# Label-weight layout for the last layer's aggregation projection: host packing of the d0–d3 slots and the operand that reads them

A Trainium2 kernel in raw Bass, reviewed for correctness before it was run.

## The reference

~~~python
import numpy as np
import jax
import jax.numpy as jnp
def _softmax(x, axis=-1):
    return jax.nn.softmax(x, axis=axis)
def _gelu(x):
    return jax.nn.gelu(x, approximate=True)
def _silu(x):
    return jax.nn.silu(x)
def _sigmoid(x):
    return jax.nn.sigmoid(x)
def _layernorm(x, axis=-1, eps=1e-05):
    m = jnp.mean(x, axis=axis, keepdims=True)
    v = jnp.var(x, axis=axis, keepdims=True)
    return (x - m) / jnp.sqrt(v + eps)
def _scatter_add(tgt, idx, src, axis=0):
    return tgt.at[idx].add(src)
def _segment_sum(src, seg, n):
    return jax.ops.segment_sum(src, seg, n)
kernel_name = 'mk_adj_seq_d4_adj_r2_8ef9cc'
def setup_inputs(seed: int=0):
    np.random.seed(seed)
    _w = jnp.asarray
    def _rec_inputs():
        import jax
        import jax.numpy as jnp
        _gk = jax.random.key(seed)
        x = -0.0002928 + 1 * jax.random.normal(jax.random.fold_in(_gk, 1), (64, 128, 256), jnp.float32)
        _a = jax.random.bernoulli(jax.random.fold_in(_gk, 2), 0.125, (64, 128, 128))
        adj = _a.astype(jnp.int32)
        return (x, adj)
    x, adj = _rec_inputs()
    def _L0_gnn_setup():
        import jax, jax.numpy as jnp
        import numpy as np
        HIDDEN = 256
        NHEADS = 8
        ALPHA = 0.1
        NUM_HOP = 4
        MASK_VAL = -16384.0
        LN_EPS = 1e-05
        key = jax.random.key(seed)
        ks = jax.random.split(key, 10)
        B, N, H = (8, 512, HIDDEN)
        s = 1.0 / np.sqrt(H)
        x = jax.random.normal(ks[0], (B, N, H), dtype=jnp.float32)
        adj = jax.random.randint(ks[1], (B, N, N), 0, 2, dtype=jnp.int32)
        Wq = jax.random.uniform(ks[2], (H, H), jnp.float32, -s, s)
        bq = jax.random.uniform(ks[3], (H,), jnp.float32, -s, s)
        Wk = jax.random.uniform(ks[4], (H, H), jnp.float32, -s, s)
        bk = jax.random.uniform(ks[5], (H,), jnp.float32, -s, s)
        Wv = jax.random.uniform(ks[6], (H, H), jnp.float32, -s, s)
        bv = jax.random.uniform(ks[7], (H,), jnp.float32, -s, s)
        gamma = jnp.ones((H,), jnp.float32)
        beta = jnp.zeros((H,), jnp.float32)
        return {'x': x, 'adj': adj, 'Wq': Wq, 'bq': bq, 'Wk': Wk, 'bk': bk, 'Wv': Wv, 'bv': bv, 'gamma': gamma, 'beta': beta}
    _L0_gnn_all = _L0_gnn_setup()
    _L0_gnn_in = {k: v for k, v in _L0_gnn_all.items() if k in ('Wq', 'bq', 'Wk', 'bk', 'Wv', 'bv', 'gamma', 'beta')}
    del _L0_gnn_all
    def _L1_gnn_setup():
        import jax, jax.numpy as jnp
        import numpy as np
        import math
        D = 256
        B, L = (8, 1024)
        EPS = 1e-05
        def layer_norm(y, gamma, beta):
            mu = jnp.mean(y, axis=-1, keepdims=True)
            var = jnp.mean(jnp.square(y - mu), axis=-1, keepdims=True)
            return (y - mu) * jax.lax.rsqrt(var + EPS) * gamma + beta
        key = jax.random.key(seed)
        ks = jax.random.split(key, 8)
        s = 1.0 / math.sqrt(D)
        x = jax.random.normal(ks[0], (B, L, D), dtype=jnp.float32)
        adj = jax.random.randint(ks[1], (B, L, L), 0, 2, dtype=jnp.int32)
        Wq = jax.random.normal(ks[2], (D, D), dtype=jnp.float32) * s
        Wk = jax.random.normal(ks[3], (D, D), dtype=jnp.float32) * s
        Wv = jax.random.normal(ks[4], (D, D), dtype=jnp.float32) * s
        Wo = jax.random.normal(ks[5], (D, D), dtype=jnp.float32) * s
        bo = jnp.zeros((D,), dtype=jnp.float32)
        gamma = jnp.ones((D,), dtype=jnp.float32)
        beta = jnp.zeros((D,), dtype=jnp.float32)
        return {'x': x, 'adj': adj, 'Wq': Wq, 'Wk': Wk, 'Wv': Wv, 'Wo': Wo, 'bo': bo, 'gamma': gamma, 'beta': beta}
    _L1_gnn_all = _L1_gnn_setup()
    _L1_gnn_in = {k: v for k, v in _L1_gnn_all.items() if k in ('Wq', 'Wk', 'Wv', 'Wo', 'bo', 'gamma', 'beta')}
    del _L1_gnn_all
    def _L2_gnn_setup():
        import jax, jax.numpy as jnp
        import numpy as np
        B, N, D, H = (4, 1024, 256, 8)
        HD = D // H
        EPS = 1e-05
        key = jax.random.key(seed)
        ks = jax.random.split(key, 12)
        x = jax.random.normal(ks[0], (B, N, D), dtype=jnp.float32)
        adj = jax.random.randint(ks[1], (B, N, N), 0, 2, dtype=jnp.int32)
        adj = jnp.maximum(adj, jnp.eye(N, dtype=jnp.int32)[None, :, :])
        s = 1.0 / np.sqrt(D)
        Wq = jax.random.uniform(ks[2], (D, D), jnp.float32, -s, s)
        bq = jnp.zeros((D,), jnp.float32)
        Wk = jax.random.uniform(ks[3], (D, D), jnp.float32, -s, s)
        bk = jnp.zeros((D,), jnp.float32)
        Wv = jax.random.uniform(ks[4], (D, D), jnp.float32, -s, s)
        bv = jnp.zeros((D,), jnp.float32)
        Wo = jax.random.uniform(ks[5], (D, D), jnp.float32, -s, s)
        bo = jnp.zeros((D,), jnp.float32)
        gamma = jnp.ones((D,), jnp.float32)
        beta = jnp.zeros((D,), jnp.float32)
        return {'x': x, 'adj': adj, 'Wq': Wq, 'bq': bq, 'Wk': Wk, 'bk': bk, 'Wv': Wv, 'bv': bv, 'Wo': Wo, 'bo': bo, 'gamma': gamma, 'beta': beta}
    _L2_gnn_all = _L2_gnn_setup()
    _L2_gnn_in = {k: v for k, v in _L2_gnn_all.items() if k in ('Wq', 'bq', 'Wk', 'bk', 'Wv', 'bv', 'Wo', 'bo', 'gamma', 'beta')}
    del _L2_gnn_all
    def _L3_gnn_setup():
        import jax, jax.numpy as jnp
        import numpy as np
        B, N, H, D = (8, 512, 256, 4)
        EPS = 1e-08
        LN_EPS = 1e-05
        def _linear(x, W, b):
            return x @ W.T + b
        key = jax.random.key(seed)
        ks = jax.random.split(key, 20)
        inp = {'adj': jax.random.randint(ks[0], (B, N, N), 0, D + 1, dtype=jnp.int32), 'relative_pos': jax.random.randint(ks[1], (B, N, N), 0, 16, dtype=jnp.int32), 'hid': jax.random.normal(ks[2], (B, N, H), dtype=jnp.float32), 'Wd': jax.random.normal(ks[3], (H, D * H), dtype=jnp.float32) * (1.0 / np.sqrt(D * H)), 'bd': jnp.zeros((H,), jnp.float32)}
        s = 1.0 / np.sqrt(H)
        for i, nm in enumerate(['ri', 'rh', 'zi', 'zh', 'ni', 'nh']):
            inp['W' + nm] = jax.random.normal(ks[4 + i], (H, H), dtype=jnp.float32) * s
            inp['b' + nm] = jnp.zeros((H,), jnp.float32)
        inp['gamma'] = jnp.ones((H,), jnp.float32)
        inp['beta'] = jnp.zeros((H,), jnp.float32)
        return inp
    _L3_gnn_all = _L3_gnn_setup()
    _L3_gnn_in = {k: v for k, v in _L3_gnn_all.items() if k in ('Wd', 'bd', 'Wri', 'bri', 'Wrh', 'brh', 'Wzi', 'bzi', 'Wzh', 'bzh', 'Wni', 'bni', 'Wnh', 'bnh', 'gamma', 'beta')}
    del _L3_gnn_all
    return {'x': x, 'adj': adj, 'L0_gnn_Wq': _L0_gnn_in['Wq'], 'L0_gnn_bq': _L0_gnn_in['bq'], 'L0_gnn_Wk': _L0_gnn_in['Wk'], 'L0_gnn_bk': _L0_gnn_in['bk'], 'L0_gnn_Wv': _L0_gnn_in['Wv'], 'L0_gnn_bv': _L0_gnn_in['bv'], 'L0_gnn_gamma': _L0_gnn_in['gamma'], 'L0_gnn_beta': _L0_gnn_in['beta'], 'L1_gnn_Wq': _L1_gnn_in['Wq'], 'L1_gnn_Wk': _L1_gnn_in['Wk'], 'L1_gnn_Wv': _L1_gnn_in['Wv'], 'L1_gnn_Wo': _L1_gnn_in['Wo'], 'L1_gnn_bo': _L1_gnn_in['bo'], 'L1_gnn_gamma': _L1_gnn_in['gamma'], 'L1_gnn_beta': _L1_gnn_in['beta'], 'L2_gnn_Wq': _L2_gnn_in['Wq'], 'L2_gnn_bq': _L2_gnn_in['bq'], 'L2_gnn_Wk': _L2_gnn_in['Wk'], 'L2_gnn_bk': _L2_gnn_in['bk'], 'L2_gnn_Wv': _L2_gnn_in['Wv'], 'L2_gnn_bv': _L2_gnn_in['bv'], 'L2_gnn_Wo': _L2_gnn_in['Wo'], 'L2_gnn_bo': _L2_gnn_in['bo'], 'L2_gnn_gamma': _L2_gnn_in['gamma'], 'L2_gnn_beta': _L2_gnn_in['beta'], 'L3_gnn_Wd': _L3_gnn_in['Wd'], 'L3_gnn_bd': _L3_gnn_in['bd'], 'L3_gnn_Wri': _L3_gnn_in['Wri'], 'L3_gnn_bri': _L3_gnn_in['bri'], 'L3_gnn_Wrh': _L3_gnn_in['Wrh'], 'L3_gnn_brh': _L3_gnn_in['brh'], 'L3_gnn_Wzi': _L3_gnn_in['Wzi'], 'L3_gnn_bzi': _L3_gnn_in['bzi'], 'L3_gnn_Wzh': _L3_gnn_in['Wzh'], 'L3_gnn_bzh': _L3_gnn_in['bzh'], 'L3_gnn_Wni': _L3_gnn_in['Wni'], 'L3_gnn_bni': _L3_gnn_in['bni'], 'L3_gnn_Wnh': _L3_gnn_in['Wnh'], 'L3_gnn_bnh': _L3_gnn_in['bnh'], 'L3_gnn_gamma': _L3_gnn_in['gamma'], 'L3_gnn_beta': _L3_gnn_in['beta']}
def reference(x, adj, L0_gnn_Wq, L0_gnn_bq, L0_gnn_Wk, L0_gnn_bk, L0_gnn_Wv, L0_gnn_bv, L0_gnn_gamma, L0_gnn_beta, L1_gnn_Wq, L1_gnn_Wk, L1_gnn_Wv, L1_gnn_Wo, L1_gnn_bo, L1_gnn_gamma, L1_gnn_beta, L2_gnn_Wq, L2_gnn_bq, L2_gnn_Wk, L2_gnn_bk, L2_gnn_Wv, L2_gnn_bv, L2_gnn_Wo, L2_gnn_bo, L2_gnn_gamma, L2_gnn_beta, L3_gnn_Wd, L3_gnn_bd, L3_gnn_Wri, L3_gnn_bri, L3_gnn_Wrh, L3_gnn_brh, L3_gnn_Wzi, L3_gnn_bzi, L3_gnn_Wzh, L3_gnn_bzh, L3_gnn_Wni, L3_gnn_bni, L3_gnn_Wnh, L3_gnn_bnh, L3_gnn_gamma, L3_gnn_beta):
    import jax
    import jax.numpy as jnp
    def _L0_gnn_ref(x, adj, Wq, bq, Wk, bk, Wv, bv, gamma, beta):
        import jax, jax.numpy as jnp
        import numpy as np
        HIDDEN = 256
        NHEADS = 8
        ALPHA = 0.1
        NUM_HOP = 4
        MASK_VAL = -16384.0
        LN_EPS = 1e-05
        B, N, H = x.shape
        u = H // NHEADS
        q = x @ Wq.T + bq
        k = x @ Wk.T + bk
        v = x @ Wv.T + bv
        qh = q.reshape(B, N, NHEADS, u).transpose(0, 2, 1, 3)
        kh = k.reshape(B, N, NHEADS, u).transpose(0, 2, 1, 3)
        vh = v.reshape(B, N, NHEADS, u).transpose(0, 2, 1, 3)
        scores = jnp.einsum('bhnd,bhmd->bhnm', qh, kh)
        mask = (adj == 0)[:, None, :, :]
        scores = jnp.where(mask, MASK_VAL, scores)
        pros = jax.nn.softmax(scores, axis=-1)
        z_init = vh
        z = z_init
        for _ in range(NUM_HOP):
            z = (1.0 - ALPHA) * jnp.einsum('bhnm,bhmd->bhnd', pros, z) + ALPHA * z_init
        h_prime = z.transpose(0, 2, 1, 3).reshape(B, N, H)
        y = x + h_prime
        mu = jnp.mean(y, axis=-1, keepdims=True)
        var = jnp.mean((y - mu) ** 2, axis=-1, keepdims=True)
        return (y - mu) / jnp.sqrt(var + LN_EPS) * gamma + beta
    def _L1_gnn_ref(x, adj, Wq, Wk, Wv, Wo, bo, gamma, beta):
        import jax, jax.numpy as jnp
        import numpy as np
        import math
        D = 256
        B, L = (8, 1024)
        EPS = 1e-05
        def layer_norm(y, gamma, beta):
            mu = jnp.mean(y, axis=-1, keepdims=True)
            var = jnp.mean(jnp.square(y - mu), axis=-1, keepdims=True)
            return (y - mu) * jax.lax.rsqrt(var + EPS) * gamma + beta
        d_out = Wq.shape[1]
        scale = 1.0 / math.sqrt(d_out)
        Q = x @ Wq
        K = x @ Wk
        V = x @ Wv
        sc = jnp.einsum('bld,bmd->blm', Q, K) * scale
        mask = adj == 0
        sc = jnp.where(mask, -jnp.inf, sc)
        all_inf = jnp.all(mask, axis=-1, keepdims=True)
        sc = jnp.where(all_inf, 0.0, sc)
        w = jax.nn.softmax(sc, axis=-1)
        out = jnp.einsum('blm,bmd->bld', w, V)
        y = x + out @ Wo + bo
        return layer_norm(y, gamma, beta)
    def _L2_gnn_ref(x, adj, Wq, bq, Wk, bk, Wv, bv, Wo, bo, gamma, beta):
        import jax, jax.numpy as jnp
        import numpy as np
        B, N, D, H = (4, 1024, 256, 8)
        HD = D // H
        EPS = 1e-05
        b, n, d = x.shape
        scale = 1.0 / np.sqrt(HD).astype(np.float32)
        q = (x @ Wq + bq).reshape(b, n, H, HD)
        k = (x @ Wk + bk).reshape(b, n, H, HD)
        v = (x @ Wv + bv).reshape(b, n, H, HD)
        scores = jnp.einsum('bnhd,bmhd->bhnm', q, k) * scale
        mask = (adj == 0)[:, None, :, :]
        scores = jnp.where(mask, jnp.float32(-jnp.inf), scores)
        attn = jax.nn.softmax(scores, axis=-1)
        h = jnp.einsum('bhnm,bmhd->bnhd', attn, v).reshape(b, n, d)
        h = h @ Wo + bo
        y = h + x
        mu = jnp.mean(y, axis=-1, keepdims=True)
        var = jnp.mean(jnp.square(y - mu), axis=-1, keepdims=True)
        return (y - mu) * jax.lax.rsqrt(var + EPS) * gamma + beta
    def _L3_gnn_ref(adj, relative_pos, hid, Wd, bd, Wri, bri, Wrh, brh, Wzi, bzi, Wzh, bzh, Wni, bni, Wnh, bnh, gamma, beta):
        import jax, jax.numpy as jnp
        import numpy as np
        B, N, H, D = (8, 512, 256, 4)
        EPS = 1e-08
        LN_EPS = 1e-05
        def _linear(x, W, b):
            return x @ W.T + b
        dt = hid.dtype
        labels = jnp.arange(1, D + 1, dtype=adj.dtype)
        mask = (adj[None] == labels[:, None, None, None]).astype(dt)
        weight = mask / (jnp.sum(mask, axis=-1, keepdims=True) + EPS)
        agg = jnp.einsum('dbmn,bnh->bmdh', weight, hid).reshape(hid.shape[0], hid.shape[1], D * H)
        out = jax.nn.relu(_linear(agg, Wd, bd))
        r = jax.nn.sigmoid(_linear(out, Wri, bri) + _linear(hid, Wrh, brh))
        z = jax.nn.sigmoid(_linear(out, Wzi, bzi) + _linear(hid, Wzh, bzh))
        n = jnp.tanh(_linear(out, Wni, bni) + r * _linear(hid, Wnh, bnh))
        out = (1.0 - z) * n + z * hid
        mu = jnp.mean(out, axis=-1, keepdims=True)
        var = jnp.var(out, axis=-1, keepdims=True)
        return (out - mu) / jnp.sqrt(var + LN_EPS) * gamma + beta
    x = _L0_gnn_ref(x, adj, L0_gnn_Wq, L0_gnn_bq, L0_gnn_Wk, L0_gnn_bk, L0_gnn_Wv, L0_gnn_bv, L0_gnn_gamma, L0_gnn_beta)
    x = _L1_gnn_ref(x, adj, L1_gnn_Wq, L1_gnn_Wk, L1_gnn_Wv, L1_gnn_Wo, L1_gnn_bo, L1_gnn_gamma, L1_gnn_beta)
    x = _L2_gnn_ref(x, adj, L2_gnn_Wq, L2_gnn_bq, L2_gnn_Wk, L2_gnn_bk, L2_gnn_Wv, L2_gnn_bv, L2_gnn_Wo, L2_gnn_bo, L2_gnn_gamma, L2_gnn_beta)
    x = _L3_gnn_ref(adj, adj, x, L3_gnn_Wd, L3_gnn_bd, L3_gnn_Wri, L3_gnn_bri, L3_gnn_Wrh, L3_gnn_brh, L3_gnn_Wzi, L3_gnn_bzi, L3_gnn_Wzh, L3_gnn_bzh, L3_gnn_Wni, L3_gnn_bni, L3_gnn_Wnh, L3_gnn_bnh, L3_gnn_gamma, L3_gnn_beta)
    return x
_drawn_inputs = setup_inputs
def setup_inputs(seed=0):
    import zlib
    import numpy as np
    out = dict(_drawn_inputs(seed))
    spreads = {'L0_gnn_gamma': (1.0, 0.2),
     'L0_gnn_beta': (0.0, 0.1),
     'L1_gnn_bo': (0.0, 0.1),
     'L1_gnn_gamma': (1.0, 0.2),
     'L1_gnn_beta': (0.0, 0.1),
     'L2_gnn_bq': (0.0, 0.8),
     'L2_gnn_bk': (0.0, 0.8),
     'L2_gnn_bv': (0.0, 0.1),
     'L2_gnn_bo': (0.0, 0.1),
     'L2_gnn_gamma': (1.0, 0.2),
     'L2_gnn_beta': (0.0, 0.1),
     'L3_gnn_bd': (0.0, 0.1),
     'L3_gnn_bri': (0.0, 0.657),
     'L3_gnn_brh': (0.0, 0.677),
     'L3_gnn_bzi': (0.0, 0.1),
     'L3_gnn_bzh': (0.0, 0.1),
     'L3_gnn_bni': (0.0, 0.1),
     'L3_gnn_bnh': (0.0, 0.1),
     'L3_gnn_gamma': (1.0, 0.2),
     'L3_gnn_beta': (0.0, 0.1)}
    factors = {'L0_gnn_bq': 5.099, 'L0_gnn_bk': 8.0, 'L3_gnn_Wri': 2.967}
    for name, (base, spread) in spreads.items():
        noise = np.random.default_rng([zlib.crc32(name.encode()), seed]).standard_normal(out[name].shape)
        drawn = base * np.exp(spread * noise) if base else spread * noise
        out[name] = jnp.asarray(drawn.astype(out[name].dtype))
    for name, factor in factors.items():
        out[name] = (out[name] * factor).astype(out[name].dtype)
    return out
~~~

## The kernel before

This version passed the check below.

Parts that the change does not touch are left out, as marked.

~~~python
from contextlib import ExitStack
import numpy as np
import concourse.bass as bass
from concourse import mybir
P = 128
GRAPHS = 64
D = 256
NC = D // P
HEADS = 8
HD = D // HEADS
HC = P // HD
LABELS = 4
G = 2
ROUNDS = GRAPHS // G
GN = G * P
LN_EPS = 1e-5
DEG_EPS = 1e-8
ALPHA = 0.1
HOPS = 4
ALU = mybir.AluOpType
ACT = mybir.ActivationFunctionType
AX_X = mybir.AxisListType.X
# ... lines 23 to 26 left out
GROUPS = [["k0"], ["q0"], ["v0"], ["q2", "k2", "v2", "d0"], ["d1", "d2", "d3", "ri"], ["zi", "ni", "rh", "zh"],
          ["nh", "wo2"]]
LOADED = [n for names in GROUPS for n in names]
SLOT = {n: i for i, n in enumerate(LOADED + ["g1", "vo1"])}
SPLIT = {"k0": 1, "q0": 2, "v0": 3, "g1": 4, "vo1": 5, "3": 6, "4": 7, "5": 8, "6": 9}
COLS = ["bq0", "bk0", "bq2", "bk2", "bd", "bri", "brh", "bzi", "bzh", "bni", "bnh",
        "gamma0", "beta0", "gamma1", "beta1", "gamma2", "beta2"]
COL = {n: NC * i for i, n in enumerate(COLS)}
SCALED = ["r", "z", "nh", "q2"]
SCOL = {n: NC * i for i, n in enumerate(SCALED)}
ROWS = ["bv0", "gamma0", "beta0", "gamma1", "beta1", "gamma3", "beta3", "bv2"]
ROW = {n: i for i, n in enumerate(ROWS)}
ROWS_ONCE = ["bo1", "bo2"]
SB = G * NC
IDLE = {("p0", 0, 0): 10, ("n1", 0, 0): 12, ("g1", 0, 0): 10, ("p0", 2, 1): 17, ("p1", 0, 0): 9,
# ... lines 42 to 45 left out
ORDER = {
# ... lines 47 to 76 left out
def table(engine):
    steps = []
    for token in " ".join(ORDER[engine]).split():
        name, _, lag = token.partition("@")
        step, _, part = name.partition(".")
        steps.append((step, int(part or 0), int(lag or 0)))
    return steps
APART = 2
EXTRA = {"s02": APART}
HEADS2 = [2, 3, 0, 1]
LAST_LAG = max(lag + EXTRA.get(step, 0) for engine in ORDER for step, _, lag in table(engine))
# ... lines 88 to 93 left out
def exists(it):
    return 0 <= it < ROUNDS
def starts(it):
    return it == 0
class Signal:
    def __init__(self, sem, per_pair):
        self.sem, self.per_pair = sem, per_pair
    def at(self, it, k):
        return it * self.per_pair + k
def wait(eng, signal, it, k):
    eng.wait_ge(signal.sem, signal.at(it, k))
# ... lines 105 to 107 left out
def gnn_program(nc, x, xt, adj, adjt, weights, l1_weights, cols, rows, out):
    ctx = ExitStack()
    with ctx:
        def sb(name, shape, dt=F32):
            return ctx.enter_context(nc.sbuf_tensor(name, shape, dt))
        def sem(name):
            return ctx.enter_context(nc.semaphore(name))
        def signal(name, per_pair):
            return Signal(sem(name), per_pair)
        def over(tensor, name, shape, dt, skip=0):
            return nc.alloc_sbuf_tensor_at(name, shape, dt, offset=nc.lookup_mloc(tensor).addr + skip)
        ident = sb("ident", [P, P])
        w_hi = sb("w_hi", [P, len(SLOT), NC, D], F32R)
        w_lo = sb("w_lo", [P, len(SLOT), NC, D], F32R)
        col = sb("col", [P, NC * len(COLS)])
        scol = sb("scol", [P, NC * len(SCALED)])
# ... lines 124 to 152 left out
        adjT3 = sb("adjT3", [P, G, P], I32)
        wT = [sb(f"wT_{u}", [P, G, LABELS, P], F32R) for u in range(2)]
        sb("gap_1", [P, 16])
        xw = sb("xw", [P, 8 * D])
# ... lines 157 to 160 left out
        nT = sb("nT", [P, NC, GN])
        wT_b = sb("wT_b", [P, G, LABELS, P], BF16)
        ones = sb("ones", [P, 2], BF16)
        degree, rcnt = sb("degree", [P, G, LABELS]), sb("rcnt", [P, G, LABELS])
        y = [sb(f"y{L}", [P, G, D]) for L in range(4)]
        xn = [sb(f"xn{L}", [P, G, D]) for L in range(2)]
# ... lines 167 to 184 left out
        STAGE = [(0, 0), (0, 1), (0, 2), (2, 0), (0, 0), (1, 0), (2, 0)]
        L1_STAGE = 1
        A0, B0, C0, X1, A2, B2, A3, B3 = (ctx.enter_context(nc.psum_tensor(f"bank_{n}", [P, 512], F32))
                                          for n in ("A0", "B0", "C0", "X1", "A2", "B2", "A3", "B3"))
        AB0, AB2, BA3 = (A0, B0), (A2, B2), (B3, A3)
        xt_loaded, x_loaded, stored = signal("xt_loaded", 32), signal("x_loaded", 16), signal("stored", 16)
        adj_loaded = [signal(f"adj_loaded{L}", 16) for L in range(4)]
        x0_hi, x0_lo = signal("x0_hi", 1), signal("x0_lo", 1)
        absent_ready = signal("absent_ready", 1)
        proj0 = signal("proj0", 3)
        k0_ready, q0_ready, vn0_ready, xv_ready = (signal(n, 1) for n in ("k0_ready", "q0_ready", "vn0_ready",
                                                                          "xv_ready"))
        s02_ready = signal("s02_ready", 2)
        filled0, max0, exp0, r0_ready, e0_ready, p0_t, pt0_ready = (
            signal(n, k) for n, k in (("filled0", 4), ("max0", 4), ("exp0", 4), ("r0_ready", 4),
                                      ("e0_ready", 4), ("p0_t", 4), ("pt0_ready", 4)))
        o0, z0_ready, z0_back = (signal(n, G * HOPS) for n in ("o0", "z0_ready", "z0_back"))
        vz_ready = signal("vz_ready", G * (HOPS - 1))
        ne1_ready, proj1, q1_ready, vn1_ready = (signal(n, k) for n, k in (("ne1_ready", 1), ("proj1", 2),
                                                                          ("q1_ready", 1), ("vn1_ready", 1)))
        s1_ready, filled1, max1, exp1, r1_ready, e1_ready, p1_t, pt1_ready, o1 = (
            signal(n, 1) for n in ("s1_ready", "filled1", "max1", "exp1", "r1_ready", "e1_ready", "p1_t", "pt1_ready", "o1"))
        absent2_ready, proj2 = signal("absent2_ready", 1), signal("proj2", 3)
        k2_ready, q2_ready, v2_ready = (signal(f"{n}2_ready", 1) for n in "kqv")
        filled2, max2, exp2, r2_ready, e2_ready, p2_t, pt2_ready = (
            signal(n, k) for n, k in (("filled2", 4), ("max2", 4), ("exp2", 4), ("r2_ready", 4),
                                      ("e2_ready", 4), ("p2_t", 4), ("pt2_ready", 4)))
        o2, z2_hi, z2_lo, z2_back = (signal(n, G) for n in ("o2", "z2_hi", "z2_lo", "z2_back"))
        masked, wtb_ready, counted, guarded, rcnt_ready = (signal(n, 1) for n in ("masked", "wtb_ready", "counted",
                                                                                  "guarded", "rcnt_ready"))
        labelled, xw_hi_ready, xw_lo_ready, agg_t = (signal(n, SB) for n in ("labelled", "xw_hi_ready", "xw_lo_ready",
                                                                             "agg_t"))
        first_sum, summed_up = signal("first_sum", G), signal("summed_up", G * (LABELS - 1))
        out_t, out32, o_hi, o_lo = (signal(n, 1) for n in ("out_t", "out32", "o_hi", "o_lo"))
        nh_t, nh_ready, r_t, r_ready, ni_t, z_t, z_ready = (
            signal(n, 1) for n in ("nh_t", "nh_ready", "r_t", "r_ready", "ni_t", "z_t", "z_ready"))
        gated, summed, n_ready, mix_a, mix_b, mixed, mixed_t = (
            signal(n, 1) for n in ("gated", "summed", "n_ready", "mix_a", "mix_b", "mixed", "mixed_t"))
        y_sum = [signal(f"y_sum{L}", (G, 1, G)[L]) for L in range(3)]
        stats_ready, mv_ready, var_ready, rstd_ready, nrm_ready = (
            [signal(f"{n}{L}", 1) for L in range(4)] for n in ("stats_ready", "mv_ready", "var_ready", "rstd_ready",
                                                               "nrm_ready"))
        n_t, xhi_ready, xt32, xlo_ready = ([None] + [signal(f"{n}{L}", 1) for L in (1, 2, 3)]
                                           for n in ("n_t", "xhi_ready", "xt32", "xlo_ready"))
        scaled, xn_ready = ([signal(f"{n}{L}", 1) for L in (0, 1, 3)] for n in ("scaled", "xn_ready"))
        w_loaded = [sem(f"w_loaded_{j}") for j in range(len(GROUPS))]
        l1_loaded, l1_prod, w_read, w_split = (sem(n) for n in ("l1_loaded", "l1_prod", "w_read", "w_split"))
        col_loaded, row_loaded, row_once_loaded = (sem(n) for n in ("col_loaded", "row_loaded", "row_once_loaded"))
        eye, cleared, consts, pre, cols_made, rows_made = (sem(n) for n in ("eye", "cleared", "consts", "pre", "cols_made",
                                                                            "rows_made"))
        x_v = x.rearrange("(r g) n d -> r n g d", g=G)
        xt_v = xt.rearrange("(r g) (c p) n -> r p c g n", g=G, p=P)
        adj_v = adj.rearrange("(r g) n m -> r n g m", g=G)
        adjt_v = adjt.rearrange("(r g) m n -> r m g n", g=G)
        out_v = out.rearrange("(r g) n d -> r n g d", g=G)
        def rowc(name, n=G):
            return row[:, ROW[name]:ROW[name] + 1, :].to_broadcast([P, n, D])
        def colc(name, c):
            return col[:, COL[name] + c:COL[name] + c + 1]
        def scolc(name, c):
            return scol[:, SCOL[name] + c:SCOL[name] + c + 1]
        def flat(t):
            return t[:].rearrange("p a b -> p (a b)")
        def group(t, j):
            i = SLOT[GROUPS[j][0]]
            return t[:, i:i + len(GROUPS[j])].rearrange("p s c d -> p (s c d)")
        def staged(j):
            i, first = STAGE[j]
            return stage[i][:, first:first + len(GROUPS[j])]
        def slot(t, n):
            return t[:, SLOT[n]].rearrange("p c d -> p (c d)")
        L1_PROD = (("g1", float(D) ** -0.5, X1), ("vo1", 1.0, A2))
        block = ctx.enter_context(nc.Block())
        @block.sync
        def _(sp):
            def load_xt(r):
                for c in range(NC):
                    sp.dma_start(xt_in[:, c], xt_v[r][:, c]).then_inc(xt_loaded.sem, 16)
            def load_x(r):
                sp.dma_start(x_in[:], x_v[r]).then_inc(x_loaded.sem, 16)
            def load_adj(L, r):
                sp.dma_start((absent, adj1, absent2, adjT3)[L][:], (adjt_v if L == 3 else adj_v)[r]).then_inc(adj_loaded[L].sem, 16)
            def load_weights(j):
                i = SLOT[GROUPS[j][0]]
                sp.dma_start(staged(j), weights[:, i:i + len(GROUPS[j])]).then_inc(w_loaded[j], 16)
            load_xt(0)
            load_weights(0)
            sp.dma_start(col[:], cols).then_inc(col_loaded, 16)
            load_weights(1)
            load_adj(0, 0)
            load_weights(2)
            sp.dma_start(row[:], rows[0:len(ROWS)].unsqueeze(0).to_broadcast([P, len(ROWS), D])).then_inc(row_loaded, 16)
            sp.dma_start(stage[L1_STAGE][:], l1_weights).then_inc(l1_loaded, 16)
            load_x(0)
            load_weights(3)
            for L in (1, 2, 3):
                load_adj(L, 0)
            sp.dma_start(row_once[:], rows[len(ROWS):].unsqueeze(0).to_broadcast([P, len(ROWS_ONCE), D]))\
                .then_inc(row_once_loaded, 16)
            sp.wait_ge(w_split, SPLIT["v0"])
            load_weights(4)
            for step, part, it in periods("sync"):
                if step == "ld_xt" and not starts(it):
                    wait_before(sp, x0_lo, it, 1)
                    load_xt(it)
                if step == "ld_x" and not starts(it):
                    wait_before(sp, y_sum[0], it, G)
                    load_x(it)
                if step == "ld_adj" and not starts(it):
                    if part in (0, 2):
                        wait_before(sp, filled0 if part == 0 else filled2, it, HC)
                    else:
                        wait_before(sp, filled1 if part == 1 else masked, it, 1)
                    load_adj(part, it)
                if step == "ldw" and starts(it):
                    if part == 0:
                        sp.wait_ge(l1_prod, 2)
                    else:
                        sp.wait_ge(w_split, SPLIT["3"])
                    load_weights(5 + part)
                if step == "store":
                    wait(sp, xn_ready[2], it, 1)
                    sp.dma_start(out_v[it], y[3][:]).then_inc(stored.sem, 16)
            sp.wait_ge(stored.sem, stored.at(ROUNDS, 0))
        @block.tensor
        def _(pe):
            def project(bank, names, first=True, last=True):
                for oc in range(NC):
                    w = slice(oc * P, (oc + 1) * P)
                    terms = []
                    for n, x_hi, x_lo in names:
                        terms += [(t[:, SLOT[n], kc, w], x_hi[:, kc, :]) for kc in range(NC) for t in (w_hi, w_lo)]
                        terms += [(w_hi[:, SLOT[n], kc, w], x_lo[:, kc, :]) for kc in range(NC)]
                    for i, (a, b) in enumerate(terms):
                        mm = nc.tensor.matmul(bank[:, oc * GN:(oc + 1) * GN], a, b,
                                              start=first and i == 0 and (last or oc == 0),
                                              stop=last and i == len(terms) - 1 and (first or oc == NC - 1))
                return mm
            def natural(bank, n, x_hi, x_lo):
                for g in range(G):
                    xs = slice(g * P, (g + 1) * P)
                    terms = [(x_hi[:, c, xs], t[:, SLOT[n], c, :]) for c in range(NC) for t in (w_hi, w_lo)]
                    terms += [(x_lo[:, c, xs], w_hi[:, SLOT[n], c, :]) for c in range(NC)]
                    for i, (a, b) in enumerate(terms):
                        mm = nc.tensor.matmul(bank[:, g * D:(g + 1) * D], a, b, start=i == 0, stop=i == len(terms) - 1)
                return mm
            def transpose_y(bank, t):
                for c in range(NC):
                    for g in range(G):
                        mm = nc.tensor.transpose(bank[:, c * GN + g * P:c * GN + (g + 1) * P],
                                                 t[:, g, c * P:(c + 1) * P], ident[:])
                return mm
            def scores(runs):
                for g in range(G):
                    for c in range(NC):
                        at, ns = (g * NC + c) * P, slice(g * P, (g + 1) * P)
                        for banks, qT, kT, heads in runs:
                            for b, h in zip(banks, heads):
                                hs = slice(h * HD, (h + 1) * HD)
                                mm = nc.tensor.matmul(b[:, at:at + P], qT[hs, c, ns], kT[hs, c, ns],
                                                      start=True, stop=True)
                return mm
            def transpose_heads(bank, E, h):
                for g in range(G):
                    for c in range(NC):
                        at = (g * NC + c) * P
                        mm = nc.tensor.transpose(bank[:, at:at + P], E[:, h, g, c], ident[:])
                return mm
            def attend(bank, vnat, PT, g, order=range(HC)):
                for h in range(HEADS):
                    c, hh = divmod(h, HC)
                    mm = nc.tensor.matmul(bank[hh * HD:(hh + 1) * HD, c * P:(c + 1) * P],
                                          vnat[:, g, h * HD:(h + 1) * HD], PT[:, order.index(hh), g, c],
                                          start=True, stop=True)
                return mm
            def keep_running(count, bank):
                for _ in range(count):
# ... lines 362 to 364 left out
            for step, part, it in periods("tensor"):
# ... lines 366 to 383 left out
                if step == "v0":
# ... lines 385 to 387 left out
                    natural(C0, "v0", xT_hi[0], xT_lo[0]).then_inc(proj0.sem, 1)
                if step == "l1w" and starts(it):
                    pe.wait_ge(l1_loaded, 16)
                    s = stage[L1_STAGE]
                    for (n, _, bank), (i, j) in zip(L1_PROD, ((0, 1), (2, 3))):
                        for kc in range(NC):
                            for jc in range(NC):
                                mm = nc.tensor.matmul(bank[:, kc * D:(kc + 1) * D], s[:, i, jc, kc * P:(kc + 1) * P],
                                                      s[:, j, jc, :], start=jc == 0, stop=jc == NC - 1)
                        mm.then_inc(l1_prod, 1)
# ... lines 398 to 415 left out
                if step == "p0":
                    if starts(it) and part == 0:
                        pe.wait_ge(eye, 1)
                    wait(pe, e0_ready, it, part + 1)
# ... lines 420 to 469 left out
                    mm.then_inc(o1.sem, 1)
                if step == "n2":
                    if starts(it):
                        pe.wait_ge(w_split, SPLIT["3"])
                    wait(pe, nrm_ready[1], it, 1)
                    wait_before(pe, y_sum[2], it, 1)
                    transpose_y(A2, y[1]).then_inc(n_t[2].sem, 1)
                if step == "k2":
                    wait(pe, xhi_ready[2], it, 1)
                    wait(pe, xlo_ready[2], it, 1)
                    wait_before(pe, y_sum[2], it, 2)
                    project(B2, [("k2", xT_hi[2], xT_lo[2])]).then_inc(proj2.sem, 1)
                if step == "q2":
                    wait(pe, xt32[2], it, 1)
                    project(A2, [("q2", xT_hi[2], xT_lo[2])]).then_inc(proj2.sem, 1)
                if step == "v2":
                    wait(pe, k2_ready, it, 1)
                    natural(B2, "v2", xT_hi[2], xT_lo[2]).then_inc(proj2.sem, 1)
                if step == "p2":
                    wait(pe, e2_ready, it, part + 1)
                    if part < 2:
                        wait(pe, exp2, it, part + 3)
                    else:
                        wait(pe, pt2_ready, it, part - 1)
                    transpose_heads(AB2[part % 2], E2, part).then_inc(p2_t.sem, 1)
                if step == "hop2":
                    wait(pe, pt2_ready, it, 4)
                    attend(AB2[part], vnat2, PT2, part, HEADS2).then_inc(o2.sem, 1)
                if step == "wo2":
                    if starts(it) and part == 0:
                        pe.wait_ge(w_split, SPLIT["6"])
                    wait(pe, z2_lo, it, part + 1)
                    n, xs = SLOT["wo2"], slice(part * P, (part + 1) * P)
                    terms = [(zT2_hi[:, c, xs], t[:, n, c, :]) for c in range(NC) for t in (w_hi, w_lo)]
                    terms += [(zT2_lo[:, c, xs], w_hi[:, n, c, :]) for c in range(NC)]
                    for i, (a, b) in enumerate(terms):
                        mm = nc.tensor.matmul(AB2[part][:, D:2 * D], a, b, start=i == 0, stop=i == len(terms) - 1)
                    mm.then_inc(z2_back.sem, 1)
                if step == "n3":
                    if starts(it):
                        pe.wait_ge(w_split, SPLIT["6"])
                    wait(pe, nrm_ready[2], it, 1)
                    wait_before(pe, nrm_ready[3], it, 1)
                    transpose_y(A3, y[2]).then_inc(n_t[3].sem, 1)
                if step == "cnt":
                    wait(pe, wtb_ready, it, 1)
                    wait_before(pe, summed, it, 1)
                    for g in range(G):
                        for d in range(LABELS):
                            mm = nc.tensor.matmul(B3[:, 2 * (g * LABELS + d):2 * (g * LABELS + d) + 2], wT_b[:, g, d],
                                                  ones[:], start=True, stop=True)
                    mm.then_inc(counted.sem, 1)
                if step == "lab":
                    g, pair = divmod(part, LABELS // 2)
                    if part == 0:
                        wait(pe, xlo_ready[3], it, 1)
                        wait(pe, guarded, it, 1)
                    if part == 1:
                        wait(pe, xt32[3], it, 1)
                    if part >= 2:
                        wait(pe, summed_up, it, (1, 3)[part - 2])
                    n = SLOT[f"d{2 * pair}"]
                    for kc in range(NC):
                        for j, (a, w) in enumerate(((xT_hi, w_hi), (xT_lo, w_hi), (xT_hi, w_lo))):
                            mm = nc.tensor.matmul(BA3[part % 2][:, :], a[3][:, kc, g * P:(g + 1) * P],
                                                  w[:, n:n + 2, kc, :], start=kc == 0 and j == 0,
                                                  stop=kc == NC - 1 and j == 2)
                    mm.then_inc(labelled.sem, 1)
                if step == "agg":
                    g, pair = divmod(part, LABELS // 2)
                    wait(pe, xw_lo_ready, it, part + 1)
                    wait(pe, masked, it, 1)
                    for d in range(2):
                        for xs in (xw_hi, xw_lo):
                            mm = nc.tensor.matmul(BA3[part % 2][:, d * D:(d + 1) * D], wT[it % 2][:, g, 2 * pair + d],
                                                  xs[:, part % 2, d], start=xs is xw_hi, stop=xs is xw_lo)
                    mm.then_inc(agg_t.sem, 1)
                if step == "out":
                    wait(pe, summed_up, it, G * (LABELS - 1))
                    transpose_y(A3, agg).then_inc(out_t.sem, 1)
                if step == "nh":
                    wait(pe, summed_up, it, G * (LABELS - 1))
                    project(B3, [("nh", xT_hi[3], xT_lo[3])]).then_inc(nh_t.sem, 1)
                if step == "rh":
                    wait(pe, out32, it, 1)
                    project(A3, [("rh", xT_hi[3], xT_lo[3])], last=False)
                if step == "ri":
                    wait(pe, o_lo, it, 1)
                    project(A3, [("ri", oT_hi, oT_lo)], first=False).then_inc(r_t.sem, 1)
                if step == "ni":
                    wait(pe, nh_ready, it, 1)
                    wait(pe, o_lo, it, 1)
                    project(B3, [("ni", oT_hi, oT_lo)]).then_inc(ni_t.sem, 1)
                if step == "z":
                    wait(pe, r_ready, it, 1)
                    project(A3, [("zh", xT_hi[3], xT_lo[3]), ("zi", oT_hi, oT_lo)]).then_inc(z_t.sem, 1)
                if step == "mixt":
                    wait(pe, mixed, it, 1)
                    for g in range(G):
                        for c in range(NC):
                            mm = nc.tensor.transpose(A3[:, g * D + c * P:g * D + (c + 1) * P],
                                                     oT[:, c, g * P:(g + 1) * P], ident[:])
                    mm.then_inc(mixed_t.sem, 1)
        @block.scalar
        def _(act):
            def split_hi(j):
                act.wait_ge(w_loaded[j], 16)
                nc.scalar.activation(group(w_hi, j), staged(j).rearrange("p s c d -> p (s c d)"),
                                     ACT.Copy).then_inc(w_read, 1)
            def x0(it):
                wait(act, xt_loaded, it, 32)
                wait_before(act, proj0, it, 3)
                nc.scalar.activation(flat(xT_hi[0]), xt_in[:].rearrange("p c g n -> p (c g n)"),
                                     ACT.Copy).then_inc(x0_hi.sem, 1)
            x0(0)
            split_hi(0)
            for step, part, it in periods("scalar"):
                if step == "x0" and not starts(it):
                    x0(it)
                if step in ("k0", "q0"):
                    i = "kq".index(step[0])
                    if starts(it) and step == "k0":
                        act.wait_ge(col_loaded, 16)
                    wait(act, proj0, it, i + 1)
                    for c in range(NC):
                        a = nc.scalar.activation((kT0, qT0)[i][:, c, :], C0[:, c * GN:(c + 1) * GN], ACT.Identity,
                                                 bias=colc(f"b{step}", c))
                    a.then_inc((k0_ready, q0_ready)[i].sem, 1)
                if step == "l1w" and starts(it):
                    for k, (n, scale, bank) in enumerate(L1_PROD):
                        act.wait_ge(l1_prod, k + 1)
                        nc.scalar.activation(slot(w_hi, n), bank[:, :], ACT.Copy, scale=scale).then_inc(w_read, 1)
                if step == "split" and starts(it):
                    split_hi(part)
                if step == "exp0":
# ... lines 605 to 619 left out
                if step in ("hi1", "hi2", "hi3", "t1", "t2", "t3"):
                    L = int(step[-1])
# ... lines 622 to 724 left out
        def _(pool):
# ... lines 726 to 730 left out
            for step, part, it in periods("gpsimd"):
# ... lines 732 to 755 left out
                if step in ("sc", "sh"):
                    i = (0, 1, None, 2)[part]
                    to = (xn[0], xn[1], None, y[3])[part]
                    if step == "sc":
                        if starts(it) and part == 0:
                            pool.wait_ge(rows_made, 1)
                        wait(pool, nrm_ready[part], it, 1)
# ... lines 763 to 772 left out
        def _(dve):
# ... lines 774 to 794 left out
            for step, part, it in periods("vector"):
                if step == "x0" and not starts(it):
                    x0(it)
                if step == "l1w" and starts(it):
                    for n, scale, bank in L1_PROD:
                        dve.wait_ge(w_read, SPLIT[n])
                        nc.vector.scalar_tensor_tensor(slot(w_lo, n), bank[:, :], scale, slot(w_hi, n).bitcast(F32),
                                                       ALU.mult, ALU.subtract).then_inc(w_split, 1)
                if step == "split" and starts(it):
                    split_lo(part)
                if step == "cols" and starts(it):
                    dve.wait_ge(col_loaded, 16)
                    for n in "rz":
# ... lines 808 to 810 left out
                    for n, b, scale in (("nh", "bnh", 0.5), ("q2", "bq2", float(HD) ** -0.5)):
                        for c in range(NC):
# ... lines 813 to 815 left out
                            else:
                                settle(a)
                if step == "rows" and starts(it):
                    dve.wait_ge(row_loaded, 16)
                    dve.wait_ge(row_once_loaded, 16)
# ... lines 821 to 823 left out
                if step in ("fill0", "fill2"):
                    L = int(step[-1])
# ... lines 826 to 885 left out
                if step == "nrm":
                    wait(dve, rstd_ready[part], it, 1)
                    if part == 3:
                        wait_before(dve, stored, it, 16)
                    for g in range(G):
                        a = nc.vector.tensor_scalar(y[part][:, g, :], src[g], mv[part][:, g, 0:1],
                                                    rstd[part][:, g:g + 1], ALU.subtract, ALU.mult)
                    a.then_inc(nrm_ready[part].sem, 1)
                if step in ("lo1", "lo2", "lo3"):
                    L = int(step[-1])
# ... lines 896 to 940 left out
                if step == "mask":
                    wait(dve, adj_loaded[3], it, 16)
                    if it >= 2:
                        wait(dve, agg_t, it - 2, SB)
                    for d in range(LABELS):
                        a = nc.vector.tensor_scalar(wT[it % 2][:, :, d, :], adjT3[:], float(d + 1), None, ALU.is_equal)
                    a.then_inc(masked.sem, 1)
                if step == "guard":
                    wait(dve, counted, it, 1)
                    count = B3[:, 0:2 * G * LABELS].rearrange("p (g d two) -> p g d two", g=G, d=LABELS)
                    nc.vector.tensor_scalar(degree[:], count[:, :, :, 0], DEG_EPS, None, ALU.add)\
                        .then_inc(guarded.sem, 1)
                if step == "rcnt":
                    wait(dve, guarded, it, 1)
                    nc.vector.reciprocal(rcnt[:], degree[:]).then_inc(rcnt_ready.sem, 1)
                if step == "xlo":
                    wait(dve, xw_hi_ready, it, part + 1)
                    nc.vector.tensor_tensor(xw_lo[:, part % 2].rearrange("p d f -> p (d f)"), BA3[part % 2][:, :],
                                            xw_hi[:, part % 2].bitcast(F32).rearrange("p d f -> p (d f)"),
                                            ALU.subtract).then_inc(xw_lo_ready.sem, 1)
                if step == "acc":
                    g, n = divmod(part, LABELS - 1)
                    n += 1
                    i, d = 2 * g + n // 2, n % 2
                    if n == 1:
                        wait(dve, first_sum, it, g + 1)
                    else:
                        wait(dve, summed_up, it, part)
                    if n == 2:
                        wait(dve, agg_t, it, i + 1)
                    nc.vector.scalar_tensor_tensor(agg[:, g], BA3[i % 2][:, d * D:(d + 1) * D], rcnt[:, g, n:n + 1],
                                                   agg[:, g], ALU.mult, ALU.add).then_inc(summed_up.sem, 1)
                if step == "o_hi":
                    wait(dve, out32, it, 1)
                    nc.vector.tensor_copy(flat(oT_hi), flat(oT)).then_inc(o_hi.sem, 1)
                if step == "o_lo":
                    wait(dve, o_hi, it, 1)
                    nc.vector.tensor_tensor(flat(oT_lo), flat(oT), flat(oT_hi).bitcast(F32),
                                            ALU.subtract).then_inc(o_lo.sem, 1)
                if step == "gate":
                    wait(dve, r_ready, it, 1)
                    wait(dve, nh_ready, it, 1)
                    nc.vector.scalar_tensor_tensor(flat(nT), flat(rT), 1.0, flat(nT), ALU.add, ALU.mult)\
                        .then_inc(gated.sem, 1)
                if step == "sum":
                    wait(dve, ni_t, it, 1)
                    wait(dve, gated, it, 1)
                    nc.vector.tensor_tensor(flat(nT), B3[:, :], flat(nT), ALU.add).then_inc(summed.sem, 1)
                if step == "mixa":
                    wait(dve, n_ready, it, 1)
                    nc.vector.tensor_tensor(flat(oT), flat(xT3), flat(nT), ALU.subtract).then_inc(mix_a.sem, 1)
                if step == "mixb":
                    wait(dve, z_ready, it, 1)
                    wait(dve, mix_a, it, 1)
                    nc.vector.scalar_tensor_tensor(flat(oT), flat(zT), 1.0, flat(oT), ALU.add, ALU.mult)\
                        .then_inc(mix_b.sem, 1)
                if step == "mixc":
                    wait(dve, mix_b, it, 1)
                    nc.vector.scalar_tensor_tensor(flat(oT), flat(oT), 0.5, flat(nT), ALU.mult, ALU.add)\
                        .then_inc(mixed.sem, 1)
_OUTS = [((GRAPHS, P, D), "float32")]
def kernel(**inputs):
    import concourse.bacc as _bacc
    from concourse.bass_utils import run_bass_kernel_spmd as _run
    def chunked(w):
        return np.asarray(w).reshape(-1, P, D).transpose(1, 0, 2)
    v = {k: np.asarray(a) for k, a in inputs.items()}
    w = {f"{n}0": v[f"L0_gnn_W{n}"].T for n in "qkv"}
    w.update({f"{n}2": v[f"L2_gnn_W{n}"] for n in "qkv"})
    w.update({f"d{d}": v["L3_gnn_Wd"].T[D * d:D * d + D] for d in range(LABELS)})
    w.update({n: v[f"L3_gnn_W{n}"].T for n in ("ri", "zi", "ni", "rh", "zh", "nh")})
    w["wo2"] = v["L2_gnn_Wo"]
    l1 = [v["L1_gnn_Wq"].T, v["L1_gnn_Wk"].T, v["L1_gnn_Wv"].T, v["L1_gnn_Wo"]]
    vec = {f"b{n}{L}": v[f"L{L}_gnn_b{n}"] for L in (0, 2) for n in "qkv"}
    vec.update({f"b{n}": v[f"L3_gnn_b{n}"] for n in ("d", "ri", "rh", "zi", "zh", "ni", "nh")})
    vec.update({f"{n}{L}": v[f"L{L}_gnn_{n}"] for L in range(4) for n in ("gamma", "beta")})
    vec.update({f"bo{L}": v[f"L{L}_gnn_bo"] for L in (1, 2)})
    arrays = {
        "x": v["x"],
        "xt": v["x"].transpose(0, 2, 1),
        "adj": v["adj"],
        "adjt": v["adj"].transpose(0, 2, 1),
        "weights": np.stack([chunked(w[n]) for n in LOADED], axis=1),
        "l1_weights": np.stack([chunked(a) for a in l1], axis=1),
        "cols": np.stack([vec[n].reshape(NC, P) for n in COLS]).reshape(-1, P).T,
        "rows": np.stack([vec[n] for n in ROWS + ROWS_ONCE]),
    }
    arrays = {f"in_{k}": np.ascontiguousarray(a) for k, a in arrays.items()}
    nc = _bacc.Bacc("TRN2", target_bir_lowering=False, num_devices=1)
    args = [nc.dram_tensor(n, a.shape, mybir.dt.from_np(a.dtype), kind="ExternalInput").ap()
            for n, a in arrays.items()]
    args += [nc.dram_tensor(f"out_{i}", shape, mybir.dt.from_np(np.dtype(dt)), kind="ExternalOutput").ap()
             for i, (shape, dt) in enumerate(_OUTS)]
    gnn_program(nc, *args)
    r = _run(nc, [arrays], core_ids=[0])
    return r.results[0]["out_0"]
~~~

## The change

The aggregation projection multiplies node features by two label weight blocks at once, and its moving operand was a strided view over two slots. The change repacks the four label blocks on the host so that one slot holds the same contraction chunk of both labels of a pair. Each matmul can then read one contiguous run of 512 elements. A small helper, `slot_of`, flattens a slot by index, and `slot` is rewritten on top of it.

~~~diff
--- before.py
+++ after.py
@@ -250,10 +250,12 @@
             return t[:, i:i + len(GROUPS[j])].rearrange("p s c d -> p (s c d)")
         def staged(j):
             i, first = STAGE[j]
             return stage[i][:, first:first + len(GROUPS[j])]
+        def slot_of(t, i):
+            return t[:, i].rearrange("p c d -> p (c d)")
         def slot(t, n):
-            return t[:, SLOT[n]].rearrange("p c d -> p (c d)")
+            return slot_of(t, SLOT[n])
         L1_PROD = (("g1", float(D) ** -0.5, X1), ("vo1", 1.0, A2))
         block = ctx.enter_context(nc.Block())
         @block.sync
         def _(sp):
@@ -531,9 +533,9 @@
                     n = SLOT[f"d{2 * pair}"]
                     for kc in range(NC):
                         for j, (a, w) in enumerate(((xT_hi, w_hi), (xT_lo, w_hi), (xT_hi, w_lo))):
                             mm = nc.tensor.matmul(BA3[part % 2][:, :], a[3][:, kc, g * P:(g + 1) * P],
-                                                  w[:, n:n + 2, kc, :], start=kc == 0 and j == 0,
+                                                  slot_of(w, n + kc), start=kc == 0 and j == 0,
                                                   stop=kc == NC - 1 and j == 2)
                     mm.then_inc(labelled.sem, 1)
                 if step == "agg":
                     g, pair = divmod(part, LABELS // 2)
@@ -1014,14 +1016,19 @@
     vec = {f"b{n}{L}": v[f"L{L}_gnn_b{n}"] for L in (0, 2) for n in "qkv"}
     vec.update({f"b{n}": v[f"L3_gnn_b{n}"] for n in ("d", "ri", "rh", "zi", "zh", "ni", "nh")})
     vec.update({f"{n}{L}": v[f"L{L}_gnn_{n}"] for L in range(4) for n in ("gamma", "beta")})
     vec.update({f"bo{L}": v[f"L{L}_gnn_bo"] for L in (1, 2)})
+    stored = {n: chunked(w[n]) for n in LOADED}
+    for d in range(0, LABELS, 2):
+        a, b = stored[f"d{d}"], stored[f"d{d + 1}"]
+        for kc in range(NC):
+            stored[f"d{d + kc}"] = np.stack([a[:, kc], b[:, kc]], axis=1)
     arrays = {
         "x": v["x"],
         "xt": v["x"].transpose(0, 2, 1),
         "adj": v["adj"],
         "adjt": v["adj"].transpose(0, 2, 1),
-        "weights": np.stack([chunked(w[n]) for n in LOADED], axis=1),
+        "weights": np.stack([stored[n] for n in LOADED], axis=1),
         "l1_weights": np.stack([chunked(a) for a in l1], axis=1),
         "cols": np.stack([vec[n].reshape(NC, P) for n in COLS]).reshape(-1, P).T,
         "rows": np.stack([vec[n] for n in ROWS + ROWS_ONCE]),
     }
~~~

## The check

The check is the build for the chip, then a run in the instruction-level simulator with its race detector on. The run must end, and the outputs must be finite and agree with the reference within bounds. The ways it can end:

A. it passes
B. a data race: two accesses to the same memory (SBUF, PSUM or DRAM) that nothing orders, a PSUM bank conflict among them
C. a semaphore race: a wait that different increments can meet, or an increment or clear that is not ordered with a wait and can change what the wait sees
D. deadlock or hang: instructions wait on each other for ever, whether the build finds the cycle, the simulator stops, or the run times out
E. NaN or inf turns up in an output or on the way
F. wrong values: finite, but they differ from the reference by more than the check allows
G. a read of memory that was never written or still holds another tile's data, or an access out of bounds
H. the build refuses the kernel: no space, an operand or instruction that the hardware rules do not allow, or a check of the builder such as low-precision accumulation
I. the chip stops the program with an error

## The review, before the run

The change has two halves that must agree: the host packing of `weights`, and the `lab` step that reads `w_hi` and `w_lo`. The place that deserves the least trust is the index pairing between `stored[f"d{d + kc}"]` and `slot_of(w, n + kc)`.

**Slot numbers.** `LOADED` flattens `GROUPS`, giving k0=0, q0=1, v0=2, q2=3, k2=4, v2=5, d0=6, d1=7, d2=8, d3=9, ri=10. Pair 0 has n=6 and reads slots 6 and 7. Pair 1 has n=8 and reads slots 8 and 9. The labels are consecutive even though d0 ends group 3 and d1 opens group 4, so `n + kc` never leaves its pair.

**Contents.** `chunked` gives `[128, 2, 256]`, indexed by partition, chunk and output column. The old operand `w[:, n:n + 2, kc, :]` was label a chunk kc, then label b chunk kc. The new slot n+kc is `np.stack([a[:, kc], b[:, kc]], axis=1)`, which is `[128, 2, 256]` in the same order. Flattening "p c d -> p (c d)" puts label 2·pair in columns 0–255 and 2·pair+1 in 256–511. `agg` and `acc` expect this, since `agg` multiplies half `d` of `xw_hi` and `xw_lo`, taken from this bank, by `wT` at label `2 * pair + d`, and `acc` reads the product of each label from the slice `d * D:(d + 1) * D` where `agg` put it.

**Overwriting during the repack.** `a, b` are bound before the inner loop replaces dictionary entries, and `np.stack` copies. At kc=1 both names still refer to the original chunked arrays. The trick needs `NC` equal to the pair width, and both are 2.

**Other readers of these slots.** In the code shown only `lab` looks up a `d` name. `project`, `natural` and `wo2` use other slots, whose packing is untouched. The hi/lo split works elementwise over whole groups (`group(w_hi, j)` against `staged(j)`), so a permutation within the slots passes through it unchanged. `slot` returns the same access pattern as before for `g1` and `vo1`.

**Ordering of weight writes against reads.** Pair 0's first matmul reads only slot 6, but kc=1 needs slot 7 from group 4. On the first trip `n3` executes `pe.wait_ge(w_split, SPLIT["6"])`, which is 9 and comes after the split of every group. `lab` part 0 waits on `xlo_ready[3]`, which follows from `n3`'s transposes, so all four slots are complete. Later rounds never rewrite the weights. The union of slots read per pair is the same as before.

**PSUM and semaphores.** Each `lab` still issues 2×3 matmuls into the whole of `BA3[part % 2]`, with `start` only at kc=0, j=0 and `stop` at the last. `labelled` still rises once per part, four times per round, matching `signal("labelled", SB)` with SB=4. No wait or increment changed. The bank reuse waits on `guarded`, `xt32[3]` and `summed_up` are untouched.

**Operand legality.** The moving operand is now `[128, 512]` F32R, contiguous, against an output of `[128, 512]`: one full 2 KiB bank, the 512-column limit that the Trainium skill's "TensorE: Matmul & The Clock Gate" states. The element count is unchanged and the step is simpler. The rearrange on `t[:, i]` is the form `slot` already used.

**Host shapes and names.** Every entry of `stored` is `[128, 2, 256]`, so the outer stack keeps the shape of `weights`. The DRAM tensor and its loads keep their size. `stored` in `kernel` is a different scope from the semaphore `stored` in `gnn_program`. The dtype stays float32.

**Numerics.** The products and their accumulation order over kc and j are identical, so the values in the bank should be the same as before. No new uninitialised read appears, because the slots are still loaded whole.

The remaining risk is a consumer of the d slots in the omitted lines, or an operand check that treats the flattened form differently. Neither has support in the code shown.

Chances: A 96%, B 0.7%, C 0.3%, D 0.4%, E 0.2%, F 1.4%, G 0.3%, H 0.6%, I 0.1%.

Forecast: A

## The result

The version passed the check. It also gave the right result on a Trainium2 chip.

## Which parts matter

Each of these was run through the same check:

- the change without its part at lines 535 to 535 (from `w[:, n:n + 2, kc, :], start=kc == 0 and j == 0,`) of the kernel before: gave wrong values ("output 0 (64, 128, 256): relative error 1.119e-01 (under 2e-2 is asked for); farthest at (1, 68, 172): -1.0821861028671265 for 0.11632212996482849")

## Why

The change has two halves that undo each other. The host swaps the contraction-chunk index with the label-within-pair index, and the `lab` step reads with the same swap. Each is wrong without the other.

**The pairing.** Call a pair's two blocks a and b, with chunks a0, a1, b0, b1.

- The old slots held (a0, a1) and (b0, b1). `w[:, n:n + 2, kc, :]` took chunk kc from each slot, which is a-kc, then b-kc.
- `stored[f"d{d + kc}"] = np.stack([a[:, kc], b[:, kc]], axis=1)` now makes the slots (a0, b0) and (a1, b1).
- `slot_of(w, n + kc)` reads slot kc of the pair whole, which is again a-kc, then b-kc in 512 columns.

Columns 0–255 of the bank therefore still sum x0·a0 + x1·a1, and columns 256–511 still sum x0·b0 + x1·b1. The slices `d * D:(d + 1) * D` in `agg` and `acc` keep their meaning.

**The run that decides it.** With the new packing and the old operand, the kernel gave wrong values, relative error 1.119e-01 where 2e-2 is allowed. The indices explain this. At kc=0 the old view takes block 0 of both slots, a0 and a1. At kc=1 it takes b0 and b1.

The first half becomes x0·a0 + x1·b0 and the second x0·a1 + x1·b1, so one term of each half is wrong. All slots hold loaded, finite weights, so nothing turns into NaN, no access leaves the tensor and no ordering changes. Only the comparison with the reference catches it.

The opposite half, new operand with old packing, was not run. By the same indices it gives the same mixed sums, since swapping a 2×2 arrangement is its own inverse.

**The host loop.** `a, b` are taken from `stored` before the inner loop replaces those entries, and `np.stack` builds a new array. Looking the two names up again inside the `kc` loop would have made kc=1 use the already replaced d block. That slip was not run. The scheme also needs NC to equal the two labels of a pair, and both are 2 here.

**Slots across load groups.** d0 is the last name of group 3 and d1 the first of group 4, so pair 0 spans two loads. `LOADED` flattens the groups in order, so d0 to d3 are slots 6 to 9 and `n + kc` stays inside the pair.

The host writes into the same four names before `np.stack([stored[n] for n in LOADED], axis=1)`, so the shape of `weights` is kept. `split_hi` covers whole groups elementwise, so moving blocks between slots does not affect it; the body of `split_lo` is among the lines left out.

On the first trip `wo2` and `n3` both have the tensor engine wait at `pe.wait_ge(w_split, SPLIT["6"])`, a count of 9, which covers groups 3 to 6.

**PSUM.** The operand remains 512 columns into one whole `BA3` bank, with six matmuls per part and the same `start` and `stop`. The limit of one bank per matmul, in the Trainium skill's "PSUM — Partial Sum Buffer", is met exactly as before.

**Not settled.** Nothing shown says whether the result is bit-identical to the version before, or whether the contiguous operand is faster. Parts of the program are left out. The pass speaks against another reader of the d slots that relied on the old layout, but does not display those lines.

## On a chip

The chip run is reported: this version gave the right result on a Trainium2 chip, so the simulator's verdict on values is confirmed there. What remains open is speed, since no timing is shown for the contiguous operand against the two-run one.

## The review in hindsight

The forecast was right. The deciding step was the paragraph on contents, which wrote out the old operand as "label a chunk kc, then label b chunk kc" and found the new slot `n+kc` "in the same order". It then followed the column halves on to `agg` and `acc`. The run with the operand left in its old form confirms that the index pairing, named at the review's opening as the place deserving the least trust, is what carries correctness.

The review also checked that `a, b` are bound before the dictionary entries are replaced, and that slots 6 to 9 are consecutive although the names straddle two load groups. Those are two nearby places where a slip could hide.

One thing it did not spell out is what a mismatch of the two halves would produce. Working the four blocks through the old view gives x0·a0 + x1·b0 in the first half and x0·a1 + x1·b1 in the second. These are finite wrong sums with no race and no bad access, so F was indeed the main alternative it should weigh, as its chances did.

## What to carry to other kernels

When a change moves a layout permutation to the host, write out which block each operand column meets before and after, for every value of the contraction index, and follow the columns to their consumers. The two halves must change together: here the new packing with the old operand gave finite wrong values, relative error 1.119e-01, and the comparison with the reference is what reported it. Check too that every other reader of the repacked slots is indifferent to the order or changed with it, and that an in-place repack reads its sources before replacing them.
